# A change to a kernel

A Trainium2 kernel in raw Bass. Each change is traced through the code before it is run; then its result is given, and at the end why.

## The inputs

From the reference program:

~~~python
kernel_name = 'mk_conv_seq_d2_conv_nchw512_r4_27cdda'
~~~

The reference program's inputs, by name, type and shape:

~~~text
x: float32 [4, 128, 16, 16]
L0_conv_w_qkv: float32 [384, 128, 1, 1]
L0_conv_w_dw: float32 [384, 1, 5, 5]
L0_conv_w_pw: float32 [384, 8, 1, 1]
L0_conv_w_proj: float32 [128, 256, 1, 1]
L1_conv_W_theta: float32 [64, 128]
L1_conv_b_theta: float32 [64]
L1_conv_W_phi: float32 [64, 128]
L1_conv_b_phi: float32 [64]
L1_conv_W_fuse: float32 [128, 128]
L1_conv_b_fuse: float32 [128]
~~~

## The kernel

This version passes the check below.

~~~python
from contextlib import ExitStack
import numpy as np
import concourse.bass as bass
from concourse import mybir
F32 = mybir.dt.float32
F32R = mybir.dt.float32r
ALU = mybir.AluOpType
ACT = mybir.ActivationFunctionType
AX_X = mybir.AxisListType.X
P = 128
B, C, H, W = 4, 128, 16, 16
N = H * W
E = 8
HEADS = 16
KINDS = 3
GROUPS = HEADS * KINDS
TAPS = 5
HP, WP = H // 2, W // 2
PR, PCOL = HP + 2, WP + 2
ROW = B * PCOL
PLANE = PR * ROW
WIN = 3
SLOT = HP * ROW
KROWS = WIN * 4 * E
NPIX = B * HP * WP
D = 64
EPS = 1e-15
Q, K, V = 0, 1, 2
ORDER = (K, Q, V)
CHUNKS = {K: (0, 1, 2, 3, 4), Q: (0, 2, 4), V: (0, 4)}
TLEN = GROUPS * TAPS * TAPS
TPAD = TAPS + 1
TSPAN = TPAD + TLEN
TROW = TSPAN + TAPS * TAPS
TFILL = -(-2 * E * TROW // P)
def shape_constants():
    p = np.arange(P)[:, None]
    m = np.arange(P)[None, :]
    same0 = p % HEADS == m % HEADS
    same1 = p // E == m // E
    cross = p // E == m % HEADS
    gather = p == m % 32 // E * 32 + m // 32 * E + m % E
    pick0 = (p % 32 < HEADS) & (p % HEADS == m % HEADS)
    pick1 = (p % 2 == 0) & (p % 32 // 2 == m // E)
    u, py, px = p // 32, p // 16 % 2, p // 8 % 2
    valid = []
    for v in range(WIN):
        for aa, bb in ((0, 0), (0, 1), (1, 0), (1, 1)):
            dy = 2 * u + py - (1 - aa)
            dx = 2 * v + px - (1 - bb)
            valid.append((dy >= 0) & (dy < TAPS) & (dx >= 0) & (dx < TAPS))
    total = (p % E == m[:, :32] % E) & (p // 32 == m[:, :32] // E)
    parts = [same0, same1, pick0, pick1, cross, gather, total, *valid]
    return np.concatenate([np.asarray(a, np.float32) for a in parts], axis=1)
def conv_attention_kernel(nc, x, w_qkv, w_dw, w_pw, w_proj, w_theta, b_theta, w_phi, b_phi,
                          w_fuse, b_fuse, const_in, out):
    with ExitStack() as ctx:
        def sb(name, *shape, dtype=F32):
            return ctx.enter_context(nc.sbuf_tensor(name, list(shape), dtype))
        def sem(name):
            return ctx.enter_context(nc.semaphore(name))
        xs = sb("xs", P, B, N)
        wqkv_n = sb("wqkv_n", P, KINDS, C)
        wpw_n = sb("wpw_n", P, KINDS, E)
        wproj_n = sb("wproj_n", P, 2 * P)
        wfuse_n = sb("wfuse_n", P, C)
        wth_n = sb("wth_n", D, C)
        wph_n = sb("wph_n", D, C)
        bth = sb("bth", D, 1)
        bph = sb("bph", D, 1)
        bfu = sb("bfu", P, 1)
        bth_s = sb("bth_s", D, 1)
        ident = sb("ident", P, P)
        consts = sb("consts", P, 6 * P + 32 + 4 * WIN)
        same = [consts[:, 0:P], consts[:, P:2 * P]]
        pick = consts[:, 2 * P:4 * P].rearrange("p (a m) -> p a m", a=2)
        pick_b = sb("pick_b", P, B, 2, P, dtype=F32R)
        cross, gather = consts[:, 4 * P:5 * P], consts[:, 5 * P:6 * P]
        total = consts[:, 6 * P:6 * P + 32]
        valid = consts[0:KROWS, 6 * P + 32:6 * P + 32 + 4 * WIN]
        warm = sb("warm", P, N)
        wqkv_t = sb("wqkv_t", P, KINDS, P)
        wpw_r = sb("wpw_r", P, KINDS, WIN * 4, E)
        wpw_t = sb("wpw_t", KROWS, GROUPS * E)
        wproj_t = sb("wproj_t", P, 2, P)
        wfuse_t = sb("wfuse_t", P, C)
        wtp_t = sb("wtp_t", P, 2 * D)
        taps = sb("taps", KROWS, TSPAN)
        wsel = sb("wsel", KROWS, GROUPS, 4 * WIN)
        wconv = sb("wconv", KROWS, KINDS, HEADS, 4 * WIN, E)
        planes = sb("planes", P, KINDS, 4, PLANE)
        slots = sb("slots", KROWS, KINDS, HEADS, SLOT)
        rq = [sb(f"rq{a}", P, B, N) for a in range(2)]
        kt0 = sb("kt0", P, B, 2, P)
        vt0 = sb("vt0", P, B, 2, P)
        conv = sb("conv", P, KINDS, 4, NPIX)
        kt1 = sb("kt1", P, 2, 4, P)
        vt1 = sb("vt1", P, 2, 4, P)
        vk = [sb(f"vk{a}", P, B, P) for a in range(2)]
        ks = [sb(f"ks{a}", P, B, 32) for a in range(2)]
        m2 = [sb(f"m2{a}", P, B, P) for a in range(2)]
        ksum0 = sb("ksum0", P, B)
        ksum1 = sb("ksum1", P, 4, B)
        k_copy = sb("k_copy", P, N)
        den = [sb(f"den{a}", P, N) for a in range(2)]
        rden = [sb(f"rden{a}", P, N) for a in range(2)]
        rden_hi = sb("rden_hi", P, N, dtype=F32R)
        rden_lo = sb("rden_lo", P, N, dtype=F32R)
        qs = [sb(f"qs{a}", P, B, N) for a in range(2)]
        x1 = sb("x1", P, B, N)
        theta = sb("theta", D, B, N)
        phi = sb("phi", D, B, N)
        gf = sb("gf", P, B, 2, C)
        nmx = sb("nmx", P, B, 2)
        rs = sb("rs", P, B, 2)
        rrs = sb("rrs", P, B, 2)
        kn, vn = qs[1], x1
        spare = planes[:, :, :, :].rearrange("p k a l -> p (k a l)")
        pr = spare[:, 0:2 * B * N].rearrange("p (b q n) -> p b q n", b=B, q=2)
        pt = spare[:, 2 * B * N:4 * B * N].rearrange("p (b k n) -> p b k n", b=B, k=2)
        pn = conv[:, :, :, :].rearrange("p k r n -> p (k r n)")[:, 0:2 * B * N].rearrange(
            "p (b q n) -> p b q n", b=B, q=2)
        ys = kt0[:, :, :, :].rearrange("p b t c -> p b (t c)")
        bank = [ctx.enter_context(nc.psum_tensor(f"bank{i}", [P, 512], F32)) for i in range(8)]
        taps_d = nc.dram_tensor("taps_d", [P * TFILL], F32, kind="Internal").ap()
        planes_d = [nc.dram_tensor(f"planes_d{k}", [4, P, PLANE], F32, kind="Internal").ap()
                    for k in (Q, K)]
        ld_wqkv, ld_x, ld_const = sem("ld_wqkv"), sem("ld_x"), sem("ld_const")
        ld_wpw, ld_wproj, ld_wl1, ld_bias = sem("ld_wpw"), sem("ld_wproj"), sem("ld_wl1"), sem("ld_bias")
        taps_cleared, taps_in_dram, ld_taps = sem("taps_cleared"), sem("taps_in_dram"), sem("ld_taps")
        planes_in_dram = [sem(f"planes_in_dram{k}") for k in (Q, K)]
        ld_slots = {(k, r): sem(f"ld_slots{k}{r}") for k in ORDER for r in CHUNKS[k][:-1]}
        stored = sem("stored")
        border_zero, warm_set, ident_set = sem("border_zero"), sem("warm_set"), sem("ident_set")
        pick_zero, pick_set = sem("pick_zero"), sem("pick_set")
        wconv_pool, wconv_dve, wsel_done = sem("wconv_pool"), sem("wconv_dve"), sem("wsel_done")
        wt_mm, wt_out = sem("wt_mm"), sem("wt_out")
        wpw_copied = sem("wpw_copied")
        wpw_mm, wpw_out = sem("wpw_mm"), sem("wpw_out")
        wpr_mm, wpr_out = sem("wpr_mm"), sem("wpr_out")
        wl1_mm, wl1_out = sem("wl1_mm"), sem("wl1_out")
        nat_mm, nat_act, nat_dve = sem("nat_mm"), sem("nat_act"), sem("nat_dve")
        rq0_act, rq0_dve = sem("rq0_act"), sem("rq0_dve")
        kn_act, kn_dve, vn_act, vn_dve = sem("kn_act"), sem("kn_dve"), sem("vn_act"), sem("vn_dve")
        kt0_mm, vt0_mm, kt0_out = sem("kt0_mm"), sem("vt0_mm"), sem("kt0_out")
        vt0_dve, vt0_act = sem("vt0_dve"), sem("vt0_act")
        vk_mm = [sem(f"vk_mm{a}") for a in range(2)]
        vk_out = [sem(f"vk_out{a}") for a in range(2)]
        den_mm = [sem(f"den_mm{a}") for a in range(2)]
        den_out = [sem(f"den_out{a}") for a in range(2)]
        rden_out = [sem(f"rden_out{a}") for a in range(2)]
        rden_split = [sem(f"rden_split{a}") for a in range(2)]
        m2_mm = [sem(f"m2_mm{a}") for a in range(2)]
        m2_out = [sem(f"m2_out{a}") for a in range(2)]
        m2_last_out = sem("m2_last_out")
        bc_mm = [sem(f"bc_mm{a}") for a in range(2)]
        qs_out = [sem(f"qs_out{a}") for a in range(2)]
        conv_mm, conv_act, conv_dve = sem("conv_mm"), sem("conv_act"), sem("conv_dve")
        tr_k_mm, tr_v_mm, kt1_out = sem("tr_k_mm"), sem("tr_v_mm"), sem("kt1_out")
        vt1_act, vt1_dve = sem("vt1_act"), sem("vt1_dve")
        natq_mm, rq1_act, rq1_dve = sem("natq_mm"), sem("rq1_act"), sem("rq1_dve")
        proj_mm, x1_out, tot_mm = sem("proj_mm"), sem("x1_out"), sem("tot_mm")
        ks0_sum, ks1_sum, ks_out = sem("ks0_sum"), sem("ks1_sum"), [sem(f"ks_out{a}") for a in range(2)]
        tf_mm, tp_out, gf_out = sem("tf_mm"), sem("tp_out"), [sem(f"gf_out{b}") for b in range(B)]
        bias_scaled, f_mm, nmx_out, exp_out = sem("bias_scaled"), sem("f_mm"), sem("nmx_out"), sem("exp_out")
        rrs_out, pn_out = sem("rrs_out"), sem("pn_out")
        pt_mm, pt_out = sem("pt_mm"), [sem(f"pt_out{b}") for b in range(B)]
        y_mm, y_out = sem("y_mm"), sem("y_out")
        def parity(t, py, px, order="y b x"):
            v = t[:, :, :].rearrange(f"c b (y p x q) -> c p q {order}", p=2, q=2, y=HP, x=WP)
            return v[:, py, px]
        def split(i, order="y b x"):
            return bank[i][:, :].rearrange(f"c (q {order}) -> c q {order}", q=2, b=B, y=HP, x=WP)
        def conv_weights(kind, heads):
            sel = wsel[:, :, :].rearrange("p (h k) w -> p k h w", k=KINDS)[:, kind, heads]
            pw = wpw_t[:, :].rearrange("p (h k o) -> p k h o", k=KINDS, o=E)[:, kind, heads]
            shape = [KROWS, heads.stop - heads.start, 4 * WIN, E]
            return (wconv[:, kind, heads], sel.unsqueeze(3).broadcast_to(shape),
                    pw.unsqueeze(2).broadcast_to(shape))
        def plane_rows(kind, py):
            v = planes[:, kind, 2 * py:2 * py + 2, ROW:PLANE - ROW]
            return v.rearrange("c q (m x) -> c q m x", x=PCOL)[:, :, :, 1:1 + WP]
        def plane_bank(kind, py):
            return bank[NAT[kind][py]][:, :].rearrange("c (q m x) -> c q m x", q=2, x=WP)
        NAT = {K: (4, 5), Q: (0, 3), V: (6, 7)}
        CONV = {K: (0, 3), Q: (1, 2), V: (0, 3)}
        DEN, SUMS, TR = 5, (6, 7), {K: (5, 6), V: (4, 7)}
        SPREAD, VK, M2 = ((4, 7), (1, 2)), ((4, 4), (1, 2)), ((6, 7), (4, 7))
        NATQ = (4, 7)
        FIRST, SECOND = (0, 3, 5, 6), (1, 2, 4, 7)
        def conv_out(kind, half):
            return conv[:, kind, 2 * half:2 * half + 2, :].rearrange("p r n -> p (r n)")
        def tokens(t, pair):
            return t[:, 2 * pair:2 * pair + 2].rearrange("p b t c -> p (b t c)")
        def by_phase(t, pair):
            return t[:, pair].rearrange("p a (h e) -> p h a e", e=E)
        def unbordered(t, py):
            return t[:, :, :].rearrange("c b (p m x) -> c p m b x", p=2, x=WP)[:, py]
        def nat_bank(kind, py):
            return bank[NAT[kind][py]][:, :].rearrange("c (m b x) -> c m b x", b=B, x=WP)
        def v_by_token(pair):
            return (tokens(vt0, pair).rearrange("p (t h e) -> p t e h", e=E, h=HEADS),
                    bank[6 + pair][:, :].rearrange("p (t e h) -> p t e h", e=E, h=HEADS))
        def m2_half(a, pair):
            return (m2[a][:, 2 * pair:2 * pair + 2, :].rearrange("p b c -> p (b c)"), bank[M2[a][pair]][:, 0:2 * P])
        def result_parts(b):
            return [slice(0, N)] if b < B - 1 else [slice(0, P), slice(P, N)]
        def tr_bank(i):
            return bank[i][:, :].rearrange("p (h a e) -> p h a e", a=4, e=E)
        block = ctx.enter_context(nc.Block())
        @block.sync
        def _(sp):
            sp.dma_start(wqkv_n[:, :, :], w_qkv.rearrange("(n p) c u v -> p n (c u v)", p=P)).then_inc(ld_wqkv, 16)
            sp.wait_ge(warm_set, 1)
            sp.dma_start(taps_d.rearrange("(p t) -> p t", p=P), warm[:, 0:TFILL]).then_inc(taps_cleared, 16)
            sp.dma_start(wpw_n[:, :, :], w_pw.rearrange("(n p) c u v -> p n (c u v)", p=P)).then_inc(ld_wpw, 16)
            sp.wait_ge(taps_cleared, 16)
            for px in range(2):
                rows = taps_d[px * E * TROW:(px + 1) * E * TROW].rearrange("(c t) -> c t", c=E)
                sp.dma_start(rows[:, TPAD - px:TPAD - px + TLEN].rearrange("c (g t) -> g c t", t=TAPS * TAPS),
                             w_dw.rearrange("(g c) o u v -> g c (o u v)", c=E)).then_inc(taps_in_dram, 16)
            def planes_out(i, py):
                sp.wait_ge((nat_act, nat_dve)[py], i + 1)
                a = slice(2 * py, 2 * py + 2)
                sp.dma_start(planes_d[ORDER[i]][a].rearrange("a p l -> p a l"),
                             planes[:, ORDER[i], a, :]).then_inc(planes_in_dram[ORDER[i]], 16)
            def slots_in(kind, n):
                first, end = CHUNKS[kind][n:n + 2]
                heads = slice(4 * first, 4 * end)
                sp.wait_ge(planes_in_dram[kind], 32)
                src = planes_d[kind].rearrange("a (c g) l -> (a c) g l", c=E)
                for u in range(WIN):
                    sp.dma_start(slots[32 * u:32 * (u + 1), kind, heads, :],
                                 src[:, heads, u * ROW:u * ROW + SLOT]).then_inc(ld_slots[kind, first], 16)
            sp.wait_ge(border_zero, 2)
            planes_out(0, 0)
            planes_out(0, 1)
            sp.wait_ge(taps_in_dram, 32)
            src = bass.AP(taps_d.tensor, taps_d.offset, [[TAPS, 2 * WIN], [TROW, 2 * E], [1, TSPAN]])
            sp.dma_start(taps[:, :], src).then_inc(ld_taps, 16)
            planes_out(1, 0)
            slots_in(K, 0)
            slots_in(K, 1)
            planes_out(1, 1)
            slots_in(K, 2)
            slots_in(K, 3)
            slots_in(Q, 0)
            slots_in(Q, 1)
            for py in range(2):
                sp.wait_ge((nat_act, nat_dve)[py], KINDS)
                for px in range(2):
                    for u in range(WIN):
                        a = 2 * py + px
                        sp.dma_start(slots[32 * u + E * a:32 * u + E * (a + 1), V, :, :],
                                     planes[:, V, a, u * ROW:u * ROW + SLOT]).then_inc(ld_slots[V, 0], 16)
            for b in range(B - 1):
                sp.wait_ge(y_out, b + 1)
                sp.dma_start(out[b].rearrange("c h w -> c (h w)"), ys[:, b, :]).then_inc(stored, 16)
            for half in range(2):
                sp.wait_ge(y_out, B + half)
                pixels = slice(P * half, P * (half + 1))
                sp.dma_start(out[B - 1].rearrange("c h w -> c (h w)")[:, pixels], ys[:, B - 1, pixels]).then_inc(stored, 16)
            sp.wait_ge(stored, 16 * (B + 1))
        @block.gpsimd
        def _(pool):
            nc.gpsimd.memset(ident[:, :], 0.0).then_inc(ident_set, 1)
            pool.wait_ge(ident_set, 1)
            nc.gpsimd.affine_select(out=ident[:, :], in_=ident[:, :], compare_op=ALU.not_equal, fill=1.0,
                                    base=0, pattern=[[-1, P]], channel_multiplier=1).then_inc(ident_set, 1)
            allp = planes[:, :, :, :].rearrange("c k a l -> c (k a) l")
            rows = allp.rearrange("c a (r l) -> c a r l", r=PR)
            nc.gpsimd.memset(rows[:, :, 0:PR:PR - 1, :], 0.0).then_inc(border_zero, 1)
            cols = allp[:, :, ROW:PLANE - ROW].rearrange("c a (m x) -> c a m x", x=PCOL)
            nc.gpsimd.memset(cols[:, :, :, 0:PCOL:PCOL - 1], 0.0).then_inc(border_zero, 1)
            pool.dma_start(consts[:, :], const_in).then_inc(ld_const, 16)
            nc.gpsimd.memset(pick_b[:, :, :, :].bitcast(F32), 0.0).then_inc(pick_zero, 1)
            pool.dma_start(bth[:, :], b_theta.rearrange("(p o) -> p o", o=1)).then_inc(ld_bias, 16)
            pool.dma_start(bph[:, :], b_phi.rearrange("(p o) -> p o", o=1)).then_inc(ld_bias, 16)
            pool.dma_start(bfu[:, :], b_fuse.rearrange("(p o) -> p o", o=1)).then_inc(ld_bias, 16)
            pool.wait_ge(ld_const, 16)
            pool.wait_ge(ld_taps, 16)
            for aa in range(2):
                at = TAPS * aa
                src = taps[:, at:at + TLEN].rearrange("p (g t) -> p g t", t=TAPS * TAPS)[:, :, 0:2 * WIN]
                src = src.rearrange("p g (v b) -> p g v b", b=2)
                m = valid.rearrange("p (v a b) -> p a v b", a=2, b=2)[:, aa].unsqueeze(1).broadcast_to([KROWS, GROUPS, WIN, 2])
                dst = wsel[:, :, :].rearrange("p g (v a b) -> p a g v b", a=2, b=2)[:, aa]
                nc.gpsimd.tensor_tensor(dst, src, m, ALU.mult).then_inc(wsel_done, 1)
            pool.wait_ge(pick_zero, 1)
            for b in range(B):
                rows = slice(32 * b, 32 * (b + 1))
                if b:
                    pool.wait_ge(pick_set, b)
                nc.gpsimd.tensor_copy(pick_b[rows, b], pick[rows]).then_inc(pick_set, 1)
            pool.wait_ge(pick_set, B)
            pool.wait_ge(wsel_done, 2)
            pool.wait_ge(wpw_out, 1)
            for kind in (Q, V):
                nc.gpsimd.tensor_tensor(*conv_weights(kind, slice(0, HEADS)), ALU.mult).then_inc(wconv_pool, 1)
        @block.scalar
        def _(act):
            act.dma_start(xs[:, :, :], x.rearrange("b c h w -> c b (h w)")).then_inc(ld_x, 16)
            act.dma_start(wproj_n[:, :], w_proj.rearrange("o c u v -> o (c u v)")).then_inc(ld_wproj, 16)
            act.dma_start(wfuse_n[:, :], w_fuse).then_inc(ld_wl1, 16)
            act.dma_start(wth_n[:, :], w_theta).then_inc(ld_wl1, 16)
            act.dma_start(wph_n[:, :], w_phi).then_inc(ld_wl1, 16)
            act.wait_ge(ld_wpw, 16)
            nc.scalar.activation(wpw_r[:, :, :, :], wpw_n[:, :, :].unsqueeze(2).broadcast_to([P, KINDS, WIN * 4, E]),
                                 ACT.Copy).then_inc(wpw_copied, 1)
            def plain_key_sums(images):
                act.wait_ge(kn_act, 1)
                act.wait_ge(kn_dve, 1)
                for b in images:
                    if b:
                        act.wait_ge(ks0_sum, b)
                    nc.scalar.activation(k_copy[:, :], kn[:, b, :], ACT.Copy, accum_out=ksum0[:, b:b + 1]).then_inc(ks0_sum, 1)
            for i, kind in enumerate(ORDER):
                act.wait_ge(nat_mm, 2 * i + 1)
                nc.scalar.activation(plane_rows(kind, 0), plane_bank(kind, 0), ACT.Copy).then_inc(nat_act, 1)
                if kind == K:
                    nc.scalar.activation(unbordered(kn, 0), nat_bank(K, 0), ACT.Relu).then_inc(kn_act, 1)
                if kind == Q:
                    for px in range(2):
                        nc.scalar.activation(parity(rq[0], 0, px), split(NAT[Q][0])[:, px], ACT.Relu).then_inc(rq0_act, 1)
                    plain_key_sums((0, 1))
                if kind == V:
                    nc.scalar.activation(unbordered(vn, 0), nat_bank(V, 0), ACT.Copy).then_inc(vn_act, 1)
                    plain_key_sums((2, 3))
            for pair in range(2):
                act.wait_ge(kt0_mm, pair + 1)
                nc.scalar.activation(tokens(kt0, pair), bank[4 + pair][:, :], ACT.Copy).then_inc(kt0_out, 1)
            act.wait_ge(vt0_mm, 2)
            nc.scalar.activation(*v_by_token(1), ACT.Copy).then_inc(vt0_act, 1)
            act.wait_ge(wpr_mm, 1)
            nc.scalar.activation(wproj_t[:, :, :].rearrange("p a c -> p (a c)"), bank[1][:, 0:2 * P], ACT.Copy).then_inc(wpr_out, 1)
            act.wait_ge(wl1_mm, 1)
            nc.scalar.activation(wfuse_t[:, :], bank[2][:, 0:C], ACT.Copy).then_inc(wl1_out, 1)
            nc.scalar.activation(wtp_t[:, :], bank[2][:, C:C + 2 * D], ACT.Copy).then_inc(wl1_out, 1)
            for pair in range(2):
                act.wait_ge(m2_mm[0], pair + 1)
                nc.scalar.activation(*m2_half(0, pair), ACT.Copy).then_inc(m2_out[0], 1)
            for i, kind in enumerate(ORDER):
                act.wait_ge(conv_mm, 2 * i + 1)
                nc.scalar.activation(conv_out(kind, 0), bank[CONV[kind][0]][:, :],
                                     ACT.Relu if kind == K else ACT.Copy).then_inc(conv_act, 1)
                if kind == Q:
                    for pair in range(2):
                        act.wait_ge(tr_k_mm, pair + 1)
                        nc.scalar.activation(by_phase(kt1, pair), tr_bank(TR[K][pair]), ACT.Copy).then_inc(kt1_out, 1)
                    act.wait_ge(natq_mm, 1)
                    for bb in range(2):
                        nc.scalar.activation(parity(rq[1], 1, 1 - bb, "b y x"), split(NATQ[0], "b y x")[:, bb],
                                             ACT.Relu).then_inc(rq1_act, 1)
            act.wait_ge(tr_v_mm, 1)
            nc.scalar.activation(by_phase(vt1, 0), tr_bank(TR[V][0]), ACT.Copy).then_inc(vt1_act, 1)
            act.wait_ge(m2_mm[1], 1)
            nc.scalar.activation(*m2_half(1, 0), ACT.Copy).then_inc(m2_out[1], 1)
            act.wait_ge(ld_bias, 48)
            act.wait_ge(bias_scaled, 1)
            def theta_phi(b):
                act.wait_ge(tf_mm, b + 1)
                src = bank[SECOND[b]]
                nc.scalar.activation(theta[:, b, :], src[0:D, 0:N], ACT.Identity, bias=bth_s[:, 0:1],
                                     scale=D ** -0.5).then_inc(tp_out, 1)
                nc.scalar.activation(phi[:, b, :], src[D:2 * D, 0:N], ACT.Identity, bias=bph[:, 0:1]).then_inc(tp_out, 1)
            def values(b):
                act.wait_ge(tf_mm, b + 1)
                nc.scalar.activation(gf[:, b].rearrange("p k c -> p (k c)"), bank[SECOND[b]][:, N:2 * N],
                                     ACT.Copy).then_inc(gf_out[b], 1)
            def exponentials(b):
                act.wait_ge(nmx_out, b + 1)
                for qc in range(2):
                    nc.scalar.activation(pr[:, b, qc, :], bank[FIRST[b]][:, qc * N:(qc + 1) * N], ACT.Exp,
                                         bias=nmx[:, b, qc:qc + 1],
                                         accum_out=rs[:, b, qc:qc + 1]).then_inc(exp_out, 1)
            def transposed(b):
                act.wait_ge(pt_mm, b + 1)
                nc.scalar.activation(pt[:, b].rearrange("p k n -> p (k n)"), bank[SECOND[b]][:, :], ACT.Copy).then_inc(pt_out[b], 1)
            for step, b in ((theta_phi, 0), (values, 0), (theta_phi, 1), (theta_phi, 2), (exponentials, 0),
                            (theta_phi, 3), (exponentials, 1), (exponentials, 2), (transposed, 0), (values, 2),
                            (exponentials, 3), (values, 3), (transposed, 2), (transposed, 3)):
                step(b)
        @block.vector
        def _(dve):
            nc.vector.memset(warm[:, :], 0.0).then_inc(warm_set, 1)
            dve.wait_ge(wt_mm, 1)
            src = bank[1][:, 0:KINDS * P].rearrange("c (h k e) -> c k e h", k=KINDS, e=E)
            for kind in ORDER:
                nc.vector.tensor_copy(wqkv_t[:, kind].rearrange("c (e h) -> c e h", e=E), src[:, kind]).then_inc(wt_out, 1)
            for i, kind in enumerate(ORDER):
                dve.wait_ge(nat_mm, 2 * i + 2)
                nc.vector.tensor_copy(plane_rows(kind, 1), plane_bank(kind, 1)).then_inc(nat_dve, 1)
                if kind == K:
                    nc.vector.tensor_scalar_max(unbordered(kn, 1), nat_bank(K, 1), 0.0).then_inc(kn_dve, 1)
                if kind == Q:
                    for px in range(2):
                        nc.vector.tensor_scalar_max(parity(rq[0], 1, px), split(NAT[Q][1])[:, px], 0.0).then_inc(rq0_dve, 1)
                    dve.wait_ge(wpw_mm, 1)
                    nc.vector.tensor_copy(wpw_t[:, :], bank[2][0:KROWS, 0:GROUPS * E]).then_inc(wpw_out, 1)
                if kind == V:
                    nc.vector.tensor_copy(unbordered(vn, 1), nat_bank(V, 1)).then_inc(vn_dve, 1)
            def key_sums(a, sums):
                shape = [P, B, 2, HEADS] if a == 0 else [P, B, HEADS, 2]
                if a == 0:
                    mask = same[0][:, 0:32].rearrange("p (t h) -> p t h", t=2)
                    dst = ks[0][:, :, :].rearrange("p b (t h) -> p b t h", t=2)
                else:
                    mask = same[1].rearrange("p (h e) -> p h e", e=E)[:, :, 0:2]
                    dst = ks[1][:, :, :].rearrange("p b (h t) -> p b h t", t=2)
                nc.vector.tensor_tensor(dst, sums.unsqueeze(2).unsqueeze(3).broadcast_to(shape),
                                        mask.unsqueeze(1).broadcast_to(shape), ALU.mult).then_inc(ks_out[a], 1)
            dve.wait_ge(ld_const, 16)
            dve.wait_ge(ks0_sum, B)
            key_sums(0, ksum0[:, :])
            dve.wait_ge(vt0_mm, 1)
            nc.vector.tensor_copy(*v_by_token(0)).then_inc(vt0_dve, 1)
            dve.wait_ge(wsel_done, 2)
            dve.wait_ge(wpw_out, 1)
            nc.vector.tensor_tensor(*conv_weights(K, slice(0, 8)), ALU.mult).then_inc(wconv_dve, 1)
            def attend_sums(a, n):
                dve.wait_ge(vk_mm[a], n + 1)
                if a == 0:
                    shape = [P, B * E, HEADS // 4, 4]
                    for b in range(B):
                        src = bank[VK[0][0]][:, 32 * b:32 * (b + 1)].rearrange("p (e m) -> p e m", m=4)
                        shape = [P, E, HEADS // 4, 4]
                        nc.vector.tensor_tensor(vk[0][:, b, :].rearrange("p (e j m) -> p e j m", j=HEADS // 4, m=4),
                                                src.unsqueeze(2).broadcast_to(shape),
                                                cross.rearrange("p (e j m) -> p e j m", j=HEADS // 4, m=4),
                                                ALU.mult).then_inc(vk_out[0], 1)
                else:
                    shape = [P, 2, HEADS // 4, 32]
                    src = bank[VK[1][n]][:, 0:64].rearrange("p (b m) -> p b m", m=32)
                    nc.vector.tensor_tensor(vk[1][:, n::2, :].rearrange("p b (j m) -> p b j m", m=32),
                                            src.unsqueeze(2).broadcast_to(shape),
                                            same[1].rearrange("p (j m) -> p j m", m=32).unsqueeze(1).broadcast_to(shape),
                                            ALU.mult).then_inc(vk_out[1], 1)
            def reciprocals(a):
                dve.wait_ge(den_mm[a], 1)
                nc.vector.tensor_scalar_add(den[a][:, :], bank[DEN][:, 0:N], EPS).then_inc(den_out[a], 1)
                dve.wait_ge(den_out[a], 1)
                nc.vector.reciprocal(rden[a][:, :], den[a][:, :]).then_inc(rden_out[a], 1)
                dve.wait_ge(rden_out[a], 1)
                nc.vector.tensor_copy(rden_hi[:, :], rden[a][:, :]).then_inc(rden_split[a], 1)
                dve.wait_ge(rden_split[a], 1)
                nc.vector.tensor_tensor(rden_lo[:, :], rden[a][:, :], rden_hi[:, :].bitcast(F32),
                                        ALU.subtract).then_inc(rden_split[a], 1)
            def scale_q(a, pair):
                dve.wait_ge(bc_mm[a], pair + 1)
                o = qs[a][:, 2 * pair:2 * pair + 2, :].rearrange("p b n -> p (b n)")
                q = rq[a][:, 2 * pair:2 * pair + 2, :].rearrange("p b n -> p (b n)")
                nc.vector.tensor_tensor(o, bank[SPREAD[a][pair]][:, :], q, ALU.mult).then_inc(qs_out[a], 1)
            def conv_last_rounds(i):
                kind = ORDER[i]
                dve.wait_ge(conv_mm, 2 * i + 2)
                if kind == K:
                    nc.vector.tensor_scalar_max(conv_out(kind, 1), bank[CONV[kind][1]][:, :], 0.0).then_inc(conv_dve, 1)
                else:
                    nc.vector.tensor_copy(conv_out(kind, 1), bank[CONV[kind][1]][:, :]).then_inc(conv_dve, 1)
            attend_sums(0, 0)
            nc.vector.tensor_tensor(*conv_weights(K, slice(8, HEADS)), ALU.mult).then_inc(wconv_dve, 1)
            reciprocals(0)
            conv_last_rounds(0)
            for half in range(2):
                dve.wait_ge((conv_act, conv_dve)[half], 1)
                src = conv[:, K, 2 * half:2 * half + 2, :].rearrange("p r (b n) -> p r b n", b=B)
                nc.vector.tensor_reduce(ksum1[:, 2 * half:2 * half + 2, :], src, AX_X, ALU.add).then_inc(ks1_sum, 1)
            scale_q(0, 0)
            scale_q(0, 1)
            conv_last_rounds(1)
            dve.wait_ge(natq_mm, 2)
            for bb in range(2):
                nc.vector.tensor_scalar_max(parity(rq[1], 0, 1 - bb, "b y x"), split(NATQ[1], "b y x")[:, bb],
                                            0.0).then_inc(rq1_dve, 1)
            dve.wait_ge(tot_mm, 1)
            key_sums(1, bank[6][:, 0:B])
            reciprocals(1)
            conv_last_rounds(2)
            scale_q(1, 0)
            scale_q(1, 1)
            dve.wait_ge(tr_v_mm, 2)
            nc.vector.tensor_copy(by_phase(vt1, 1), tr_bank(TR[V][1])).then_inc(vt1_dve, 1)
            attend_sums(1, 0)
            attend_sums(1, 1)
            dve.wait_ge(m2_mm[1], 2)
            nc.vector.tensor_copy(*m2_half(1, 1)).then_inc(m2_last_out, 1)
            def first_layer(b):
                dve.wait_ge(proj_mm, b + 1)
                nc.vector.tensor_tensor(x1[:, b, :], bank[FIRST[b]][:, 0:N], xs[:, b, :], ALU.add).then_inc(x1_out, 1)
            def maxima(b):
                dve.wait_ge(f_mm, b + 1)
                nc.vector.tensor_reduce(nmx[:, b, :], bank[FIRST[b]][:, :].rearrange("p (q n) -> p q n", q=2),
                                        AX_X, ALU.max, negate=True).then_inc(nmx_out, 1)
            def values(b):
                dve.wait_ge(tp_out, 2 * b + 2)
                nc.vector.tensor_copy(gf[:, b].rearrange("p k c -> p (k c)"),
                                      bank[SECOND[b]][:, N:2 * N]).then_inc(gf_out[b], 1)
            def normalize(b):
                dve.wait_ge(exp_out, 2 * b + 2)
                nc.vector.reciprocal(rrs[:, b, :], rs[:, b, :]).then_inc(rrs_out, 1)
                dve.wait_ge(rrs_out, b + 1)
                for qc in range(2):
                    nc.vector.tensor_scalar_mul(pn[:, b, qc, :], pr[:, b, qc, :], rrs[:, b, qc:qc + 1]).then_inc(pn_out, 1)
            def transposed(b):
                dve.wait_ge(pt_mm, b + 1)
                nc.vector.tensor_copy(pt[:, b].rearrange("p k n -> p (k n)"), bank[SECOND[b]][:, :]).then_inc(pt_out[b], 1)
            def result(b):
                for n, pixels in enumerate(result_parts(b)):
                    dve.wait_ge(y_mm, b + 1 + n)
                    src = bank[(FIRST[b], SECOND[b])[n]][:, pixels]
                    nc.vector.scalar_tensor_tensor(ys[:, b, pixels], src, bfu[:, 0:1], x1[:, b, pixels],
                                                   ALU.add, ALU.add).then_inc(y_out, 1)
            dve.wait_ge(ld_bias, 48)
            nc.vector.tensor_scalar_mul(bth_s[:, :], bth[:, :], D ** -0.5).then_inc(bias_scaled, 1)
            for step, b in ((first_layer, 0), (first_layer, 1), (first_layer, 2), (first_layer, 3), (maxima, 0),
                            (maxima, 1), (normalize, 0), (maxima, 2), (values, 1), (normalize, 1), (maxima, 3),
                            (normalize, 2), (transposed, 1), (normalize, 3), (result, 0), (result, 1),
                            (result, 2), (result, 3)):
                step(b)
        @block.tensor
        def _(pe):
            pe.wait_ge(warm_set, 1)
            def keep_warm(n):
                for _ in range(n):
                    nc.tensor.matmul(bank[3][:, 0:N], warm[:, 0:P], warm[:, :], start=True, stop=True)
            keep_warm(2)
            pe.wait_ge(ld_wqkv, 16)
            pe.wait_ge(ident_set, 2)
            for n in range(KINDS):
                last = nc.tensor.transpose(bank[1][:, n * P:(n + 1) * P], wqkv_n[:, n, :], ident[:, :])
            last.then_inc(wt_mm, 1)
            keep_warm(1)
            pe.wait_ge(ld_x, 16)
            def natural(i):
                kind = ORDER[i]
                pe.wait_ge(wt_out, i + 1)
                for py in range(2):
                    for px in range(2):
                        last = nc.tensor.matmul(bank[NAT[kind][py]][:, px * NPIX:(px + 1) * NPIX],
                                                wqkv_t[:, kind, :], parity(xs, py, px), start=True, stop=True)
                    last.then_inc(nat_mm, 1)
            natural(0)
            natural(1)
            pe.wait_ge(wpw_copied, 1)
            for n in range(KINDS):
                src = wpw_r[:, n].rearrange("p s e -> p (s e)")
                last = nc.tensor.transpose(bank[2][0:KROWS, n * P:(n + 1) * P], src, ident[:, :])
            last.then_inc(wpw_mm, 1)
            natural(2)
            pe.wait_ge(ld_wproj, 16)
            nc.tensor.transpose(bank[1][:, 0:P], wproj_n[:, 0:P], ident[:, :])
            nc.tensor.transpose(bank[1][:, P:2 * P], wproj_n[:, P:2 * P], ident[:, :]).then_inc(wpr_mm, 1)
            def plain_tokens(t, banks, done):
                for pair in range(2):
                    for n in range(4):
                        b, py = 2 * pair + n // 2, n % 2
                        last = nc.tensor.transpose(bank[banks[pair]][:, n * P:(n + 1) * P],
                                                   t[:, b, py * P:(py + 1) * P], ident[:, :])
                    last.then_inc(done, 1)
            pe.wait_ge(kn_act, 1)
            pe.wait_ge(kn_dve, 1)
            plain_tokens(kn, (4, 5), kt0_mm)
            pe.wait_ge(ld_wl1, 48)
            pe.wait_ge(wpw_out, 1)
            nc.tensor.transpose(bank[2][:, 0:C], wfuse_n[:, :], ident[:, :])
            nc.tensor.transpose(bank[2][:, C:C + D], wth_n[:, :], ident[0:D, 0:D])
            nc.tensor.transpose(bank[2][:, C + D:C + 2 * D], wph_n[:, :], ident[0:D, 0:D]).then_inc(wl1_mm, 1)
            pe.wait_ge(vn_act, 1)
            pe.wait_ge(vn_dve, 1)
            plain_tokens(vn, (6, 7), vt0_mm)
            def denominators(a):
                pe.wait_ge(ks_out[a], 1)
                pe.wait_ge((rq0_act, rq1_act)[a], 2)
                pe.wait_ge((rq0_dve, rq1_dve)[a], 2)
                for b in range(B):
                    last = nc.tensor.matmul(bank[DEN][32 * b:32 * (b + 1), 0:N], ks[a][:, b, :], rq[a][:, b, :],
                                            start=True, stop=True)
                last.then_inc(den_mm[a], 1)
            def projected_sums(a):
                pe.wait_ge(vk_out[a], (B, 2)[a])
                for pair in range(2):
                    for s in range(2):
                        last = nc.tensor.matmul(bank[M2[a][pair]][:, s * P:(s + 1) * P], vk[a][:, 2 * pair + s, :],
                                                wproj_t[:, a, :], start=True, stop=True)
                    last.then_inc(m2_mm[a], 1)
            def spread(a, pair):
                pe.wait_ge(rden_split[a], 2)
                pe.wait_ge(pick_set, B)
                for s in range(2):
                    b = 2 * pair + s
                    dst = bank[SPREAD[a][pair]][:, s * N:(s + 1) * N]
                    nc.tensor.matmul(dst, pick_b[:, b, a, :], rden_hi[:, :], start=True, stop=False)
                    last = nc.tensor.matmul(dst, pick_b[:, b, a, :], rden_lo[:, :], start=False, stop=True)
                last.then_inc(bc_mm[a], 1)
            def convolve(i, r):
                kind = ORDER[i]
                if (kind, r) in ld_slots:
                    pe.wait_ge(ld_slots[kind, r], 16 * WIN * (4 if kind == V else 1))
                dst = bank[CONV[kind][r // 2]]
                at = r % 2 * NPIX
                for v in range(WIN):
                    for j in range(4):
                        h = 4 * r + j
                        w = wconv[:, kind, h, 4 * v:4 * (v + 1), :].rearrange("p a o -> p (a o)")
                        src = slots[:, kind, h, :].rearrange("p (y b x) -> p b y x", b=B, x=PCOL)[:, :, :, v:v + WP]
                        last = nc.tensor.matmul(dst[32 * j:32 * (j + 1), at:at + NPIX], w, src,
                                                start=v == 0, stop=v == WIN - 1)
                if r % 2:
                    last.then_inc(conv_mm, 1)
            def by_token(kind, pair, done):
                for r in range(4):
                    src = conv[:, kind, r, pair * P:(pair + 1) * P]
                    last = nc.tensor.transpose(bank[TR[kind][pair]][:, r * P:(r + 1) * P], src, ident[:, :])
                last.then_inc(done, 1)
            pe.wait_ge(kt0_out, 2)
            denominators(0)
            pe.wait_ge(vt0_dve, 1)
            pe.wait_ge(vt0_act, 1)
            for b in range(B):
                for t in range(2):
                    for j in range(4):
                        k4 = kt0[:, b, t, :].rearrange("p (e h) -> p e h", e=E)[:, :, 4 * j:4 * j + 4]
                        dst = bank[VK[0][0]][32 * j:32 * (j + 1), 32 * b:32 * (b + 1)]
                        last = nc.tensor.matmul(dst, vt0[:, b, t, 32 * j:32 * (j + 1)], k4, start=t == 0, stop=t == 1)
            last.then_inc(vk_mm[0], 1)
            pe.wait_ge(wconv_dve, 1)
            convolve(0, 0)
            convolve(0, 1)
            pe.wait_ge(wpr_out, 1)
            projected_sums(0)
            pe.wait_ge(wconv_dve, 2)
            convolve(0, 2)
            convolve(0, 3)
            spread(0, 0)
            pe.wait_ge(m2_out[0], 2)
            spread(0, 1)
            pe.wait_ge(wconv_pool, 1)
            convolve(1, 0)
            convolve(1, 1)
            pe.wait_ge(wl1_out, 2)
            convolve(1, 2)
            convolve(1, 3)
            pe.wait_ge(conv_act, 1)
            pe.wait_ge(conv_dve, 1)
            by_token(K, 0, tr_k_mm)
            by_token(K, 1, tr_k_mm)
            pe.wait_ge(conv_act, 2)
            pe.wait_ge(conv_dve, 2)
            pe.wait_ge(qs_out[0], 2)
            for aa in range(2):
                for bb in range(2):
                    w = gather[:, 32 * (2 * aa + bb):32 * (2 * aa + bb + 1)]
                    for r in range(4):
                        last = nc.tensor.matmul(bank[NATQ[aa]][32 * r:32 * (r + 1), bb * NPIX:(bb + 1) * NPIX], w,
                                                conv[:, Q, r, :], start=True, stop=True)
                last.then_inc(natq_mm, 1)
            pe.wait_ge(kt1_out, 2)
            pe.wait_ge(ks1_sum, 2)
            for r in range(4):
                last = nc.tensor.matmul(bank[6][32 * r:32 * (r + 1), 0:B], total, ksum1[:, r, :], start=True, stop=True)
            last.then_inc(tot_mm, 1)
            pe.wait_ge(wconv_pool, 2)
            convolve(2, 0)
            denominators(1)
            convolve(2, 1)
            convolve(2, 2)
            convolve(2, 3)
            spread(1, 0)
            spread(1, 1)
            pe.wait_ge(conv_act, 3)
            pe.wait_ge(conv_dve, 3)
            by_token(V, 0, tr_v_mm)
            by_token(V, 1, tr_v_mm)
            def project(b, a):
                if a == 0:
                    pe.wait_ge(den_out[1], 1)
                    pe.wait_ge(ks_out[1], 1)
                else:
                    pe.wait_ge((m2_out[1], m2_last_out)[b // 2], 1)
                    pe.wait_ge(qs_out[1], b // 2 + 1)
                last = nc.tensor.matmul(bank[FIRST[b]][:, 0:N], m2[a][:, b, :], qs[a][:, b, :],
                                        start=a == 0, stop=a == 1)
                if a == 1:
                    last.then_inc(proj_mm, 1)
            def theta_phi_values(b):
                pe.wait_ge(x1_out, b + 1)
                dst = bank[SECOND[b]]
                nc.tensor.matmul(dst[:, 0:N], wtp_t[:, :], x1[:, b, :], start=True, stop=True)
                for kc in range(2):
                    last = nc.tensor.matmul(dst[:, N + kc * C:N + (kc + 1) * C], x1[:, b, kc * P:(kc + 1) * P],
                                            wfuse_t[:, :], start=True, stop=True)
                last.then_inc(tf_mm, 1)
            def scores(b):
                pe.wait_ge(tp_out, 2 * b + 2)
                for qc in range(2):
                    last = nc.tensor.matmul(bank[FIRST[b]][:, qc * N:(qc + 1) * N], theta[:, b, qc * P:(qc + 1) * P],
                                            phi[:, b, :], start=True, stop=True)
                last.then_inc(f_mm, 1)
            def transpose_probs(b):
                pe.wait_ge(pn_out, 2 * b + 2)
                pe.wait_ge(gf_out[b], 1)
                for kc in range(2):
                    for qc in range(2):
                        at = kc * N + qc * P
                        last = nc.tensor.transpose(bank[SECOND[b]][:, at:at + P], pn[:, b, qc, kc * P:(kc + 1) * P], ident[:, :])
                last.then_inc(pt_mm, 1)
            def attend(b):
                pe.wait_ge(pt_out[b], 1)
                for n, pixels in enumerate(result_parts(b)):
                    dst = bank[(FIRST[b], SECOND[b])[n]][:, pixels]
                    for kc in range(2):
                        last = nc.tensor.matmul(dst, gf[:, b, kc, :], pt[:, b, kc, pixels], start=kc == 0, stop=kc == 1)
                    last.then_inc(y_mm, 1)
            project(0, 0)
            project(1, 0)
            pe.wait_ge(vt1_act, 1)
            pe.wait_ge(vt1_dve, 1)
            for s in range(2):
                pe.wait_ge(qs_out[1], s + 1)
                rows = slice(D * s, D * (s + 1))
                for pair in range(2):
                    for ph in range(4):
                        for j in range(4):
                            cols = slice(32 * j, 32 * (j + 1))
                            last = nc.tensor.matmul(bank[VK[1][s]][cols, 32 * pair:32 * (pair + 1)], vt1[rows, pair, ph, cols],
                                                    kt1[rows, pair, ph, cols], start=ph == 0, stop=ph == 3)
                last.then_inc(vk_mm[1], 1)
            project(2, 0)
            projected_sums(1)
            project(3, 0)
            for b in range(B):
                project(b, 1)
            for step, b in ((theta_phi_values, 0), (theta_phi_values, 1), (theta_phi_values, 2), (scores, 0),
                            (scores, 1), (theta_phi_values, 3), (scores, 2), (scores, 3), (transpose_probs, 0),
                            (transpose_probs, 1), (attend, 0), (transpose_probs, 2), (attend, 1),
                            (transpose_probs, 3), (attend, 2), (attend, 3)):
                step(b)
_INS = ["x", "L0_conv_w_qkv", "L0_conv_w_dw", "L0_conv_w_pw", "L0_conv_w_proj", "L1_conv_W_theta",
        "L1_conv_b_theta", "L1_conv_W_phi", "L1_conv_b_phi", "L1_conv_W_fuse", "L1_conv_b_fuse"]
def kernel(**inputs):
    import concourse.bacc as bacc
    from concourse.bass_utils import run_bass_kernel_spmd
    nc = bacc.Bacc("TRN2", target_bir_lowering=False, num_devices=1)
    arrays = {n: np.ascontiguousarray(inputs[n]) for n in _INS}
    arrays["shape_constants"] = shape_constants()
    args, in_map = [], {}
    for name, a in arrays.items():
        in_map[f"in_{name}"] = a
        args.append(nc.dram_tensor(f"in_{name}", a.shape, mybir.dt.from_np(a.dtype), kind="ExternalInput").ap())
    out = nc.dram_tensor("out_0", (B, C, H, W), F32, kind="ExternalOutput").ap()
    conv_attention_kernel(nc, *args, out)
    r = run_bass_kernel_spmd(nc, [in_map], core_ids=[0])
    return r.results[0]["out_0"]
~~~

## The check

Each version is built for the chip and then run in the instruction-level simulator with its race detector on. The run must end, and the outputs must be finite and agree with the reference within bounds. A version can fail by a data race, a semaphore race, a deadlock, NaN or inf, wrong values, a read of memory that it has not written, or a refusal by the build. The simulator fills memory that was never written with NaN and refuses most reads of bytes that still belong to an earlier tile. The race detector takes semaphore waits and drains, with what follows from them, as order. Queue order serves between TensorE's matmuls and transposes, except in the row-tile case below; on another engine it does not order a compute instruction's write after an earlier compute instruction's read, whatever the distance. It also counts as data races, when nothing orders them, two engines on one PSUM bank and 32-partition quadrant, reads included; two matmuls from different row tiles of one tiling mode into one bank and quadrant; and two Pool instructions in which different Q7 cores both read or both write the same 16 partitions, the cores being counted from each operand's start partition. A wait on an engine's compute instruction covers its earlier compute instructions. Most reads of SBUF or PSUM bytes last written under another tensor's name are refused, padding included.

## Change 1, to the kernel above

~~~diff
--- before.py
+++ after.py
@@ -133,7 +133,8 @@
         stored = sem("stored")
         border_zero, warm_set, ident_set = sem("border_zero"), sem("warm_set"), sem("ident_set")
         pick_zero, pick_set = sem("pick_zero"), sem("pick_set")
-        wconv_pool, wconv_dve, wsel_done = sem("wconv_pool"), sem("wconv_dve"), sem("wsel_done")
+        wconv_pool, wconv_dve = sem("wconv_pool"), sem("wconv_dve")
+        wsel_pool, wsel_dve = sem("wsel_pool"), sem("wsel_dve")
         wt_mm, wt_out = sem("wt_mm"), sem("wt_out")
         wpw_copied = sem("wpw_copied")
         wpw_mm, wpw_out = sem("wpw_mm"), sem("wpw_out")
@@ -177,6 +178,12 @@
             shape = [KROWS, heads.stop - heads.start, 4 * WIN, E]
             return (wconv[:, kind, heads], sel.unsqueeze(3).broadcast_to(shape),
                     pw.unsqueeze(2).broadcast_to(shape))
+        def selected_taps(aa):
+            src = taps[:, TAPS * aa:TAPS * aa + TLEN].rearrange("p (g t) -> p g t", t=TAPS * TAPS)[:, :, 0:2 * WIN]
+            mask = valid.rearrange("p (v a b) -> p a v b", a=2, b=2)[:, aa]
+            dst = wsel[:, :, :].rearrange("p g (v a b) -> p a g v b", a=2, b=2)[:, aa]
+            return (dst, src.rearrange("p g (v b) -> p g v b", b=2),
+                    mask.unsqueeze(1).broadcast_to([KROWS, GROUPS, WIN, 2]))
         def plane_rows(kind, py):
             v = planes[:, kind, 2 * py:2 * py + 2, ROW:PLANE - ROW]
             return v.rearrange("c q (m x) -> c q m x", x=PCOL)[:, :, :, 1:1 + WP]
@@ -200,7 +207,7 @@
             return bank[NAT[kind][py]][:, :].rearrange("c (m b x) -> c m b x", b=B, x=WP)
         def v_by_token(pair):
             return (tokens(vt0, pair).rearrange("p (t h e) -> p t e h", e=E, h=HEADS),
-                    bank[6 + pair][:, :].rearrange("p (t e h) -> p t e h", e=E, h=HEADS))
+                    bank[(0, 3)[pair]][:, :].rearrange("p (t e h) -> p t e h", e=E, h=HEADS))
         def m2_half(a, pair):
             return (m2[a][:, 2 * pair:2 * pair + 2, :].rearrange("p b c -> p (b c)"), bank[M2[a][pair]][:, 0:2 * P])
         def result_parts(b):
@@ -279,13 +286,7 @@
             pool.dma_start(bfu[:, :], b_fuse.rearrange("(p o) -> p o", o=1)).then_inc(ld_bias, 16)
             pool.wait_ge(ld_const, 16)
             pool.wait_ge(ld_taps, 16)
-            for aa in range(2):
-                at = TAPS * aa
-                src = taps[:, at:at + TLEN].rearrange("p (g t) -> p g t", t=TAPS * TAPS)[:, :, 0:2 * WIN]
-                src = src.rearrange("p g (v b) -> p g v b", b=2)
-                m = valid.rearrange("p (v a b) -> p a v b", a=2, b=2)[:, aa].unsqueeze(1).broadcast_to([KROWS, GROUPS, WIN, 2])
-                dst = wsel[:, :, :].rearrange("p g (v a b) -> p a g v b", a=2, b=2)[:, aa]
-                nc.gpsimd.tensor_tensor(dst, src, m, ALU.mult).then_inc(wsel_done, 1)
+            nc.gpsimd.tensor_tensor(*selected_taps(0), ALU.mult).then_inc(wsel_pool, 1)
             pool.wait_ge(pick_zero, 1)
             for b in range(B):
                 rows = slice(32 * b, 32 * (b + 1))
@@ -293,7 +294,8 @@
                     pool.wait_ge(pick_set, b)
                 nc.gpsimd.tensor_copy(pick_b[rows, b], pick[rows]).then_inc(pick_set, 1)
             pool.wait_ge(pick_set, B)
-            pool.wait_ge(wsel_done, 2)
+            pool.wait_ge(wsel_pool, 1)
+            pool.wait_ge(wsel_dve, 1)
             pool.wait_ge(wpw_out, 1)
             for kind in (Q, V):
                 nc.gpsimd.tensor_tensor(*conv_weights(kind, slice(0, HEADS)), ALU.mult).then_inc(wconv_pool, 1)
@@ -316,7 +318,8 @@
                     nc.scalar.activation(k_copy[:, :], kn[:, b, :], ACT.Copy, accum_out=ksum0[:, b:b + 1]).then_inc(ks0_sum, 1)
             for i, kind in enumerate(ORDER):
                 act.wait_ge(nat_mm, 2 * i + 1)
-                nc.scalar.activation(plane_rows(kind, 0), plane_bank(kind, 0), ACT.Copy).then_inc(nat_act, 1)
+                if kind != V:
+                    nc.scalar.activation(plane_rows(kind, 0), plane_bank(kind, 0), ACT.Copy).then_inc(nat_act, 1)
                 if kind == K:
                     nc.scalar.activation(unbordered(kn, 0), nat_bank(K, 0), ACT.Relu).then_inc(kn_act, 1)
                 if kind == Q:
@@ -329,6 +332,7 @@
             for pair in range(2):
                 act.wait_ge(kt0_mm, pair + 1)
                 nc.scalar.activation(tokens(kt0, pair), bank[4 + pair][:, :], ACT.Copy).then_inc(kt0_out, 1)
+            nc.scalar.activation(plane_rows(V, 0), plane_bank(V, 0), ACT.Copy).then_inc(nat_act, 1)
             act.wait_ge(vt0_mm, 2)
             nc.scalar.activation(*v_by_token(1), ACT.Copy).then_inc(vt0_act, 1)
             act.wait_ge(wpr_mm, 1)
@@ -389,6 +393,8 @@
                 nc.vector.tensor_copy(wqkv_t[:, kind].rearrange("c (e h) -> c e h", e=E), src[:, kind]).then_inc(wt_out, 1)
             for i, kind in enumerate(ORDER):
                 dve.wait_ge(nat_mm, 2 * i + 2)
+                if kind == V:
+                    nc.vector.tensor_copy(unbordered(vn, 1), nat_bank(V, 1)).then_inc(vn_dve, 1)
                 nc.vector.tensor_copy(plane_rows(kind, 1), plane_bank(kind, 1)).then_inc(nat_dve, 1)
                 if kind == K:
                     nc.vector.tensor_scalar_max(unbordered(kn, 1), nat_bank(K, 1), 0.0).then_inc(kn_dve, 1)
@@ -397,8 +403,6 @@
                         nc.vector.tensor_scalar_max(parity(rq[0], 1, px), split(NAT[Q][1])[:, px], 0.0).then_inc(rq0_dve, 1)
                     dve.wait_ge(wpw_mm, 1)
                     nc.vector.tensor_copy(wpw_t[:, :], bank[2][0:KROWS, 0:GROUPS * E]).then_inc(wpw_out, 1)
-                if kind == V:
-                    nc.vector.tensor_copy(unbordered(vn, 1), nat_bank(V, 1)).then_inc(vn_dve, 1)
             def key_sums(a, sums):
                 shape = [P, B, 2, HEADS] if a == 0 else [P, B, HEADS, 2]
                 if a == 0:
@@ -412,9 +416,12 @@
             dve.wait_ge(ld_const, 16)
             dve.wait_ge(ks0_sum, B)
             key_sums(0, ksum0[:, :])
+            dve.wait_ge(ld_taps, 16)
+            nc.vector.tensor_tensor(*selected_taps(1), ALU.mult).then_inc(wsel_dve, 1)
             dve.wait_ge(vt0_mm, 1)
             nc.vector.tensor_copy(*v_by_token(0)).then_inc(vt0_dve, 1)
-            dve.wait_ge(wsel_done, 2)
+            dve.wait_ge(wsel_pool, 1)
+            dve.wait_ge(wsel_dve, 1)
             dve.wait_ge(wpw_out, 1)
             nc.vector.tensor_tensor(*conv_weights(K, slice(0, 8)), ALU.mult).then_inc(wconv_dve, 1)
             def attend_sums(a, n):
@@ -567,11 +574,14 @@
             nc.tensor.transpose(bank[2][:, C + D:C + 2 * D], wph_n[:, :], ident[0:D, 0:D]).then_inc(wl1_mm, 1)
             pe.wait_ge(vn_act, 1)
             pe.wait_ge(vn_dve, 1)
-            plain_tokens(vn, (6, 7), vt0_mm)
+            pe.wait_ge(rq0_act, 2)
+            pe.wait_ge(rq0_dve, 2)
+            plain_tokens(vn, (0, 3), vt0_mm)
             def denominators(a):
                 pe.wait_ge(ks_out[a], 1)
-                pe.wait_ge((rq0_act, rq1_act)[a], 2)
-                pe.wait_ge((rq0_dve, rq1_dve)[a], 2)
+                if a == 1:
+                    pe.wait_ge(rq1_act, 2)
+                    pe.wait_ge(rq1_dve, 2)
                 for b in range(B):
                     last = nc.tensor.matmul(bank[DEN][32 * b:32 * (b + 1), 0:N], ks[a][:, b, :], rq[a][:, b, :],
                                             start=True, stop=True)
@@ -627,6 +637,8 @@
             convolve(0, 0)
             convolve(0, 1)
             pe.wait_ge(wpr_out, 1)
+            pe.wait_ge(nat_act, KINDS)
+            pe.wait_ge(nat_dve, KINDS)
             projected_sums(0)
             pe.wait_ge(wconv_dve, 2)
             convolve(0, 2)
~~~

### Trace

**Step 1. Hunks in order.**
- `wsel_done` becomes `wsel_pool` and `wsel_dve`.
- `selected_taps(aa)` is added. It touches `wsel`, `taps` and `valid` in `consts`.
- `v_by_token` reads banks (0, 3) instead of (6, 7).
- Pool multiplies only `selected_taps(0)`, and its later wait becomes two waits.
- ACT skips the V copy of `plane_rows` in the loop and issues it after the two `kt0` copies. It reads bank 6, writes `planes` V and increments `nat_act`.
- DVE does the V copy to `vn` before the V plane copy; both read bank 7.
- DVE gains a wait on `ld_taps` and `selected_taps(1)`, then waits for both wsel semaphores.
- PE waits for `rq0_act` and `rq0_dve` before `plain_tokens(vn, (0, 3), vt0_mm)`.
- `denominators` keeps its rq waits only for a == 1.
- PE waits for `nat_act` and `nat_dve` at KINDS = 3 before `projected_sums(0)`.

**Step 2. Names and semaphores.** Does any use of `wsel_done` remain? Its uses were the Pool increment, the Pool wait and the DVE wait, and all three are replaced. Each new semaphore has one increment of 1 and waits for 1. Both Pool and DVE wait for both of them. No other increment can meet these waits.

**Step 3. Shapes of `selected_taps`.** TLEN = 16·3·25 = 1200 and TSPAN = 1206.
- For aa = 0 the source slice is 0:1200, and for aa = 1 it is 5:1205, both inside `taps`.
- Each gives [96, 48, 25], cut to six taps and viewed as [96, 48, 3, 2].
- The mask is 12 columns viewed as [96, 3, 2] and broadcast over 48 groups.
- The destination takes columns 4v + 2aa + b.

These are the removed code's numbers. On DVE the operands have a partition dim and three free dims, all fp32 in SBUF from partition 0. `conv_weights` on DVE has the same rank, [96, 8, 12, 8]. The two SBUF inputs start in one quadrant, so the hang described in the Trainium skill's "VectorE: DVE Perf Modes" has no first instruction here.

**Step 4. Pool and DVE both write `wsel`.** Do they overlap? With aa = 0, group 0 gets columns 0, 1, 4, 5, 8, 9; with aa = 1 it gets 2, 3, 6, 7, 10, 11. Group 47 repeats this from column 564. The bytes are disjoint. Would strided neighbours be taken as an overlap? Pool already zeroes border columns of `planes` while ACT and DVE write the interior with no wait on `border_zero`, so interleaved writes are told apart.

**Step 5. Inputs of the DVE multiply.** `dve.wait_ge(ld_const, 16)` stands before `key_sums(0, ...)`, and `dve.wait_ge(ld_taps, 16)` directly before the multiply. Both are full DMA counts. The readers of `wsel` are the K weights on DVE and the Q, V weights on Pool; each comes after both `wsel_pool` and `wsel_dve`. The second K half on DVE is later than those waits.

**Step 6. Transposes into banks 0 and 3.** Who last touched them?
- Bank 0 held natural Q, py = 0. ACT reads it in `plane_rows(Q, 0)` and then in two `rq0_act` copies.
- Bank 3 held py = 1. DVE reads it in `plane_rows(Q, 1)` and two `rq0_dve` copies.

PE waits for 2 on each semaphore, and a wait on the second copy covers the earlier plane copy. `keep_warm` writes bank 3 on PE itself, in queue order. So the new writes follow all reads.

**Step 7. Reads of the new banks.** Pair 0 fills bank 0 with four 128-column transposes and makes `vt0_mm` 1; DVE then reads bank 0 while PE fills bank 3. Pair 1 makes it 2, and ACT reads bank 3. The engines stay in separate banks. The next writers are `convolve(0, 0)` in bank 0 and `convolve(0, 2)` in bank 3. Both come after `pe.wait_ge(vt0_dve, 1)` and `pe.wait_ge(vt0_act, 1)`. Each convolution group begins with `start=v == 0`, so bits left by the transposes do not make it accumulate onto them.

**Step 8. Late reads of banks 6 and 7.** ACT now reads bank 6 after `kt0_out` reaches 2, and DVE reads bank 7 a second time after `vn_dve`. What does PE write meanwhile? The `wproj_n` transposes go to bank 1, the `kn` transposes to 4 and 5, the `wfuse_n`, `wth_n` and `wph_n` transposes to 2, the value transposes to 0 and 3, `denominators(0)` to 5, the `vk` products to 4, `convolve(0, 0)` and `(0, 1)` to 0. The first writer of 6 and 7 is `projected_sums(0)`, with M2[0] = (6, 7), and it follows the waits for `nat_act` 3 and `nat_dve` 3. `spread(0, 1)` in bank 7 and the K transposes in bank 6 are later still, after `m2_out[0]` 2. The late ACT read of natural V also needs its matmuls complete: ACT passed `nat_mm` 5 in the loop.

**Step 9. Meaning of `nat_act` counts.** ACT increments for K, then Q, then V, so 1, 2 and 3 keep their kinds. SP's `planes_out(0, ·)` and `planes_out(1, ·)` need 1 and 2, and the direct V slots need KINDS. On DVE the order K, Q, V also stands. The V plane copy does not touch the border elements.

**Step 10. Reuse of `planes`, `kn` and `vn`.** Could `pt` overwrite V planes too early? The V slot DMAs finish with `ld_slots[V, 0]` at 16·3·4 = 192, which `convolve(2, 0)` awaits. The `transposed` copies into `pt` lie behind later PE results. PE still awaits `vn_act` and `vn_dve` before transposing `vn`.

**Step 11. Removed rq waits.** `denominators(0)` reads `rq[0]` without its own wait. The same PE queue waited for both at 2 just before the value transposes, which precede it. `scale_q(0, ·)` on DVE reads ACT's half of `rq[0]` after `bc_mm[0]`, which follows those PE waits. For a == 1 both waits stay.

**Step 12. Cycles.**
- DVE waits for `ld_taps`. SP issues that load after K planes and `taps_in_dram`, needing only `nat_act` 1 and `nat_dve` 1, already given.
- Pool waits for `wsel_dve`, which needs `ks0_sum` 4 from ACT and the taps. Pool gave `ident_set`, `ld_const`'s DMA and `pick_set` earlier.
- ACT's late V plane copy needs `kt0_mm` 2. PE reaches that with `kn_act`, `kn_dve` and `ld_wproj`, none of which needs `nat_act` 3.
- PE's `rq0_dve` wait is met before DVE waits for `wpw_mm`, and PE gives that before `natural(2)`.
- PE's wait for `nat_act` 3 follows its own `kt0_mm` increments.

No circle appears.

**Step 13. Forecast.** No fault was met. The riskiest new access is ACT's late read of bank 6 against `projected_sums(0)`; `pe.wait_ge(nat_act, KINDS)` closes it. Next is the transpose into banks 0 and 3, closed by the two rq0 waits. The version is expected to pass with the same values.

Verdict before the run: it passes the check (chance of passing: 95 in 100).

### Result

The version passed the check.

## Why change 1 passed

A near version failed with a data race:

~~~text
PsumBankConflict: PSUM bank conflict (core 0): PE WRITE(bank7) and the earlier DVE READ(bank7) both use PSUM bank 7, partitions 0-31, and nothing orders them: the earlier instruction is DVE instruction #12 and engine PE is only synchronized with DVE instructions through #11.
Prior Instruction I-268 : DVE TensorCopy out=[dt.float32@planes_set+4041:[[4800, 128], [400, 2], [10, 32], [1, 8]]] in=[dt.float32@bank7_set:[[512, 128], [1, 512]]]  update:S[nat_dve]++1
[cut]
~~~

From that version to this one:

~~~diff
--- before.py
+++ after.py
@@ -208,5 +208,5 @@
         def v_by_token(pair):
             return (tokens(vt0, pair).rearrange("p (t h e) -> p t e h", e=E, h=HEADS),
-                    bank[6 + pair][:, :].rearrange("p (t e h) -> p t e h", e=E, h=HEADS))
+                    bank[(0, 3)[pair]][:, :].rearrange("p (t e h) -> p t e h", e=E, h=HEADS))
         def m2_half(a, pair):
             return (m2[a][:, 2 * pair:2 * pair + 2, :].rearrange("p b c -> p (b c)"), bank[M2[a][pair]][:, 0:2 * P])
@@ -575,9 +575,12 @@
             pe.wait_ge(vn_act, 1)
             pe.wait_ge(vn_dve, 1)
-            plain_tokens(vn, (6, 7), vt0_mm)
+            pe.wait_ge(rq0_act, 2)
+            pe.wait_ge(rq0_dve, 2)
+            plain_tokens(vn, (0, 3), vt0_mm)
             def denominators(a):
                 pe.wait_ge(ks_out[a], 1)
-                pe.wait_ge((rq0_act, rq1_act)[a], 2)
-                pe.wait_ge((rq0_dve, rq1_dve)[a], 2)
+                if a == 1:
+                    pe.wait_ge(rq1_act, 2)
+                    pe.wait_ge(rq1_dve, 2)
                 for b in range(B):
                     last = nc.tensor.matmul(bank[DEN][32 * b:32 * (b + 1), 0:N], ks[a][:, b, :], rq[a][:, b, :],
@@ -635,4 +638,6 @@
             convolve(0, 1)
             pe.wait_ge(wpr_out, 1)
+            pe.wait_ge(nat_act, KINDS)
+            pe.wait_ge(nat_dve, KINDS)
             projected_sums(0)
             pe.wait_ge(wconv_dve, 2)
~~~

The change puts the value copies first. DVE issues `unbordered(vn, 1)` with `vn_dve` and only then reads bank 7 again for `plane_rows(kind, 1)` with `nat_dve`. ACT likewise reads bank 6 for the V planes after its `kt0` copies. PE's waits for `vn_act` and `vn_dve` therefore do not cover these later reads.

The near version sent the value transposes to `(6, 7)` behind those waits alone. Its message names the prior read, a DVE TensorCopy that increments `nat_dve`, DVE instruction #12, with PE synchronized only through #11, likely the `vn_dve` copy. The PE instruction is cut off, and is likely pair 1 of `plain_tokens(vn, (6, 7), vt0_mm)`.

Here those transposes and `v_by_token` use banks 0 and 3. `rq0_act` 2 and `rq0_dve` 2 show that the last reads of natural Q have ended. The first write to 6 or 7 after natural V is `projected_sums(0)`, held by `pe.wait_ge(nat_act, KINDS)` and `pe.wait_ge(nat_dve, KINDS)`. `denominators(0)` can drop its rq waits because the same PE queue has already made them.

The deciding rule is that a wait covers an engine's work only up to the awaited instruction; the message applies it. The Trainium skill's "PSUM — Partial Sum Buffer" says that two engines on one bank and quadrant at once collide.

The trace in hindsight. The forecast was right. Step 8 decided it: it found both late reads and the first writer of banks 6 and 7, with Step 6 closing banks 0 and 3.

Step 12 is false where it says of the tap load "needing only `nat_act` 1 and `nat_dve` 1". SP also passes `sp.wait_ge(border_zero, 2)` and earlier waits for `warm_set` and `taps_cleared`, then `taps_in_dram` 32. Pool gives both border increments before it waits for `ld_taps`, so no cycle follows.

The other counts hold, among them 16·3·4 = 192 for the V slots. The pass settles the interleaved `wsel` writes in the simulator; nothing was run on a chip.

To carry over. When a copy out of a PSUM bank is moved behind the copy whose semaphore the next writer awaits, check that every later writer of that bank waits for the moved read as well, or writes another bank whose readers it awaits.
